# A change to a kernel

A Trainium2 kernel in raw Bass. Each change is traced through the code before it is run; then its result is given, and at the end why.

## The inputs

From the reference program:

~~~python
kernel_name = 'mk_xattn_ffn_d4_seqx_r4_09db22'
~~~

The reference program's inputs, by name, type and shape:

~~~text
x: float32 [4, 512, 256]
ctx_1024: float32 [4, 64, 256]
L0_xattn_Wq: float32 [256, 256]
L0_xattn_bq: float32 [256]
L0_xattn_Wkv: float32 [256, 512]
L0_xattn_bkv: float32 [512]
L0_xattn_Wo: float32 [256, 256]
L0_xattn_bo: float32 [256]
L0_ffn_router_w: float32 [256, 8]
L0_ffn_gate_proj: float32 [8, 256, 704]
L0_ffn_up_proj: float32 [8, 256, 704]
L0_ffn_down_proj: float32 [8, 704, 256]
L1_xattn_fm_w: float32 [16, 16]
L1_xattn_fm_b: float32 [16]
L1_xattn_fc_w: float32 [256, 512]
L1_xattn_fc_b: float32 [256]
L1_ffn_w_ln1: float32 [256]
L1_ffn_w_ln2: float32 [256]
L1_ffn_W_kvd: float32 [256, 64]
L1_ffn_W_qd: float32 [256, 64]
L1_ffn_W_ku: float32 [64, 128]
L1_ffn_W_qu: float32 [64, 128]
L1_ffn_W_vu: float32 [64, 256]
L1_ffn_W_ropeq: float32 [64, 128]
L1_ffn_W_ropek: float32 [256, 128]
L1_ffn_W_o: float32 [256, 256]
L1_ffn_Wg_s: float32 [256, 256]
L1_ffn_Wu_s: float32 [256, 256]
L1_ffn_Wd_s: float32 [256, 256]
L1_ffn_Wg_r: float32 [7, 256, 256]
L1_ffn_Wu_r: float32 [7, 256, 256]
L1_ffn_Wd_r: float32 [7, 256, 256]
L1_ffn_W_router: float32 [256, 7]
L1_ffn_routing_bias: float32 [7]
L2_ffn_w_gate: float32 [704, 256]
L2_ffn_w_up: float32 [704, 256]
L2_ffn_w_down: float32 [256, 704]
L3_xattn_w_q: float32 [256, 256]
L3_xattn_b_q: float32 [256]
L3_xattn_w_k: float32 [256, 256]
L3_xattn_b_k: float32 [256]
L3_xattn_w_v: float32 [256, 256]
L3_xattn_b_v: float32 [256]
L3_xattn_w_o: float32 [256, 256]
L3_xattn_b_o: float32 [256]
L3_ffn_Wg: float32 [256, 8]
L3_ffn_W1: float32 [8, 256, 512]
L3_ffn_W2: float32 [8, 256, 512]
L3_ffn_W3: float32 [8, 512, 256]
~~~

## The kernel

This version passes the check below. Parts that the changes do not touch are left out, as marked.

~~~python
from contextlib import ExitStack
import numpy as np
import concourse.bass as bass
from concourse import mybir
ALU = mybir.AluOpType
ACT = mybir.ActivationFunctionType
F32 = mybir.dt.float32
BF16 = mybir.dt.bfloat16
I32 = mybir.dt.int32
U32 = mybir.dt.uint32
AX_X = mybir.AxisListType.X
P = 128
B, S, D = 4, 512, 256
T = B * S // P
TB = S // P
KC = D // P
L = 64
H, HD = 16, 16
HC = H // KC
SCALE = HD ** -0.5
LAT = 64
HH = HD // 2
NE = 8
TOP = 2
LN_EPS, RMS_EPS, L2_EPS = 1e-5, 1e-5, 1e-12
ROUTED = (TOP * B * S + NE * (P - 1)) // P
SLOTS = ROUTED * P
NEG = -1.0e30
FP4_BLOCK = 16
CONST = {}
def _constants():
    p = np.arange(P)
    parts = {
        "ident": np.eye(P),
        "before": (p[:, None] < p[None, :]),
        "ones": np.ones((P, P)),
        "causal": np.where(p[:, None] >= p[None, :], 0.0, NEG),
        "head8": (p[:, None] // HD == np.arange(HC)[None, :]),
        "head4": (p[:, None] % (P // 2) // HD == np.arange(HC // 2)[None, :]),
        "parity": (p[:, None] // L == np.arange(2)[None, :]),
        "side": (p[:, None] % (2 * HD) // HD == np.arange(2)[None, :]),
# ... lines 42 to 47 stand in the diff
        "tri8": np.tile((np.arange(NE)[None, :] < np.arange(NE)[:, None]).ravel(), (P, 1)),
        "iota128": np.tile(np.arange(P), (P, 1)),
        "tiles": np.tile(np.arange(T), (P, 1)),
        "place": p[:, None],
        "iota64": np.tile(np.arange(L), (P, 1)),
    }
    r = p // H
    inv = np.float32(1.0) / np.float32(10000.0) ** (np.arange(0, HH, 2, dtype=np.float32) / np.float32(HH))
    freqs = np.arange(S, dtype=np.float32)[None, :] * inv[r % (HH // 2)][:, None].astype(np.float32)
    parts["cos"] = np.cos(freqs)
    parts["sin"] = np.sin(freqs)
    at = 0
    for k, v in parts.items():
        CONST[k] = (at, at + v.shape[1])
        at += v.shape[1]
    return np.concatenate([np.asarray(v, np.float32) for v in parts.values()], axis=1)
def positive(n):
    return not isinstance(n, int) or n > 0
def within(n, count):
    return n if isinstance(n, int) else n.with_bounds(min_val=0, max_val=count - 1)
class Semaphores:
    def __init__(self, nc, stage, tag):
        self.nc, self.tag, self.made = nc, tag, []
# ... lines 71 to 78 left out
def bcast(ap, axis, n):
    ap = ap.unsqueeze(axis)
    shape = list(ap.shape)
    shape[axis] = n
    return ap.broadcast_to(shape)
# ... lines 84 to 87 left out
def build(nc, ctx, ins, out):
    def sb(name, shape, dt=F32):
        return ctx.enter_context(nc.sbuf_tensor(name, shape, dt))
    consts = sb("consts", [P, ins["consts"].shape[1]])
    def const(k):
        return consts[:, CONST[k][0]:CONST[k][1]]
    ident, ones = const("ident"), const("ones")
# ... lines 95 to 102 left out
    ident_h = sb("ident_h", [P, P], BF16)
    causal_h = sb("causal_h", [P, P], BF16)
    before_h, ones_h = sb("before_h", [P, P], BF16), sb("ones_h", [P, P], BF16)
    x_rows = nc.dram_tensor("x_rows", [B * S, D], F32, kind="Internal").ap()
# ... lines 107 to 131 left out
    def spread(name, n):
        t = sb(f"s_{name}", [P, n])
        loads.append((t[:], ins[name].partition_broadcast(P)))
        return t
    first_weights = sb("first_weights", [P, 10 * D])
    def first_matrix(name, at, n_out):
        t = first_weights[:, at:at + KC * n_out].rearrange("p (k n) -> p k n", k=KC)
# ... lines 139 to 155 left out
    w.ku, w.qu, w.vu = rows("L1_ffn_W_ku", LAT, H * HH), rows("L1_ffn_W_qu", LAT, H * HH), rows("L1_ffn_W_vu", LAT, D)
# ... lines 157 to 159 left out
    for h in range(HC):
        at = h % 4 * 2 * HD + h // 4 * HD
# ... lines 162 to 169 left out
    with ExitStack() as st:
# ... lines 171 to 174 left out
        tp = st.enter_context(nc.psum_tensor("ctx_tp", [P, KC, B * L], F32))
        ctx_load = st.enter_context(nc.sbuf_tensor("ctx_load", [P, B * L // P, D], F32))
        with nc.Block() as block:
# ... lines 178 to 191 left out
            def _(dve):
                dve.wait_ge(loaded, 16 * FIRST)
                nc.vector.tensor_tensor(w.fm[:].rearrange("p (h d) -> p h d", d=HD), bcast(fm_rows[:], 1, HC),
                                        bcast(const("head8"), 2, HD), ALU.mult).then_inc(made, 1)
                nc.vector.tensor_copy(ident_h[:], ident).then_inc(prep, 1)
                nc.vector.tensor_copy(causal_h[:], const("causal")).then_inc(prep, 1)
                nc.vector.tensor_copy(before_h[:], const("before")).then_inc(prep, 1)
# ... lines 199 to 205 left out
                nc.vector.tensor_copy(ctxT[:].rearrange("p k b l -> p k (b l)"), tp[:]).then_inc(prep, 1)
# ... lines 207 to 216 left out
    def normalise(tag, x, xn, rms_weight=None, router=None, stats=None, stats_of_xn=None, arriving=None):
        with ExitStack() as st:
            sem = Semaphores(nc, st, tag)
            tmp = lambda n, s: st.enter_context(nc.sbuf_tensor(f"{tag}_{n}", s, F32))
            stats_done, step, rooted, xn_ready, turned, copied = (sem(n) for n in (
# ... lines 222 to 225 left out
            tp = [st.enter_context(nc.psum_tensor(f"{tag}_tp{j}", [P, KC, P], F32)) for j in range(4)]
# ... lines 227 to 231 left out
            with nc.Block() as block:
# ... lines 233 to 237 left out
                def _(dve):
# ... lines 239 to 263 left out
                    nc.vector.reciprocal(rstd[:], root[:]).then_inc(step, 1)
# ... lines 265 to 316 left out
    def cross_attention(tag, wq, wk, wv, wo, bq, bk, bv, bo, features=False, loads=()):
        SG = 2 if features else 1
        VD = HD * SG
        OC = H * VD // P
        PAIRS = H // 2
        QC, HQ = KC * SG, HC // SG
        with ExitStack() as st:
            sem = Semaphores(nc, st, tag)
            tmp = lambda n, s: st.enter_context(nc.sbuf_tensor(f"{tag}_{n}", s, F32))
            ps = lambda n, s: st.enter_context(nc.psum_tensor(f"{tag}_{n}", s, F32))
            kd = tmp("kd", [P, B, QC, HQ, L])
            vd = tmp("vd", [P, B, PAIRS, 2, VD])
            sc = [ps(f"sc{j}", [P, KC, HC * L]) for j in range(2)]
            ob = [ps(f"ob{j}", [P, H * VD]) for j in range(2)]
            qb, yb = ps("qb", [P, 4, P]), ps("yb", [P, D])
            prep = st.enter_context(ExitStack())
            tmp_p = lambda n, s: prep.enter_context(nc.sbuf_tensor(f"{tag}_{n}", s, F32))
            kT, vt, vz = tmp_p("kT", [P, QC, B, L]), tmp_p("vt", [P, B, H, VD]), tmp_p("vz", [P, B, D])
            k_made, k_done, k_spread, v_made, v_done, v_exp, v_spread = (sem(n) for n in (
                "kmade", "kdone", "kspread", "vmade", "vdone", "vexp", "vspread"))
            with nc.Block() as block:
# ... lines 338 to 359 left out
                def _(act):
                    if features:
                        act.wait_ge(k_made, 1)
                        for c in range(KC):
                            nc.scalar.activation(kT[:, 2 * c:2 * c + 2].rearrange("p g b l -> p (g b l)"), ob[c][:], ACT.Exp,
                                                 bias=w.fmb_signs[:, 0:1]).then_inc(k_done, 1)
                        for b in range(B):
                            act.wait_ge(v_done, b + 1)
                            for s in range(SG):
                                nc.scalar.activation(vt[:, b, :, s * HD:(s + 1) * HD],
                                                     vz[:, b, :].rearrange("p (h d) -> p h d", d=HD), ACT.Exp,
                                                     scale=(1.0, -1.0)[s]).then_inc(v_exp, 1)
# ... lines 372 to 412 left out
            pr = [tmp(f"pr{j}", [P, H, L]) for j in range(2)]
            pT, ho, hoT = tmp("pT", [P, PAIRS, P]), tmp("ho", [P, H, VD]), tmp("hoT", [P, OC, P])
            mx, sm = tmp("mx", [P, H]), tmp("sm", [P, H])
            rs = [tmp(f"rs{j}", [P, H]) for j in range(2)]
            q_made, q_done, sc_made, max_done, less_done, exp_done, sum_done, rec_done, pt_made, pt_half, o_made, \
                o_done, ot_made, ot_done, y_made, added = (sem(n) for n in (
# ... lines 419 to 421 left out
            with nc.Block() as block:
# ... lines 423 to 429 left out
                def _(pe):
# ... lines 431 to 466 left out
                    def values(t, j, b):
                        for half in range(2):
                            pe.wait_ge(pt_half, t * 2 + half + 1)
                            for r in range(half * 4, half * 4 + 4):
                                last = nc.tensor.matmul(ob[j][:, r * 2 * VD:(r + 1) * 2 * VD], pT[:, r, :],
                                                        vd[:, b, r].rearrange("p a d -> p (a d)"), start=True, stop=True)
                        last.then_inc(o_made, 1)
# ... lines 474 to 514 left out
                    def copy_outputs(t, j):
                        act.wait_ge(ot_made, t + 1)
                        nc.scalar.copy(hoT[:].rearrange("p c q -> p (c q)"), ob[j][:]).then_inc(ot_done, 1)
# ... lines 518 to 557 left out
                    def divide(t, j):
                        dve.wait_ge(rec_done, t + 1)
                        dve.wait_ge(o_made, t + 1)
                        nc.vector.tensor_tensor(ho[:], ob[j][:].rearrange("p (h d) -> p h d", d=VD),
                                                bcast(rs[j][:], 2, VD), ALU.mult).then_inc(o_done, 1)
# ... lines 563 to 593 left out
    def cross_attention_turned(tag, wq, wk, wv, wo, bq, bk, bv, bo, loads=()):
        ROWS = 4
        R = P // ROWS
        UT = 2
        U = UT * P
        UNITS = T // UT
        PER_B = S // U
        PAIRS = H // 2
        assert R == 2 * HD and P == 2 * L
        with ExitStack() as st:
            sem = Semaphores(nc, st, tag)
            tmp = lambda n, s: st.enter_context(nc.sbuf_tensor(f"{tag}_{n}", s, F32))
            ps = lambda n, s: st.enter_context(nc.psum_tensor(f"{tag}_{n}", s, F32))
# ... lines 607 to 609 left out
            nm = tmp("nm", [P, UT, P])
            bank = [ps(f"sc{r}", [P, 2, U]) for r in range(ROWS)]
            qb, ob, rb = (ps(n, [P, KC, U]) for n in ("qb", "ob", "rb"))
# ... lines 613 to 615 left out
            tmp_p = lambda n, s: prep.enter_context(nc.sbuf_tensor(f"{tag}_{n}", s, F32))
# ... lines 617 to 650 left out
                            nc.vector.tensor_tensor(kd[:, b, g], bcast(kT[:, g, b, :], 1, 2), bcast(const("side"), 2, L), ALU.mult)
# ... lines 652 to 657 left out
            nmT, pT, hoT = tmp("nmT", [P, U]), tmp("pT", [P, ROWS, KC, U]), tmp("hoT", [P, KC, U])
            ho, rc = tmp("ho", [P, KC, U]), tmp("rc", [P, P])
            q_made, q_done, s_made, max_done, nm_turned, nm_copied, st_made, exp_done, o_made, o_copied, sums_made, rec_done, \
                rec_spread, o_done, y_made, added = (sem(n) for n in (
                    "q", "qd", "s", "max", "nt", "nc", "st", "exp", "o", "oc", "sum", "rec", "spread", "od", "y", "added"))
            tile = lambda r: slice(r * R, (r + 1) * R)
            with nc.Block() as block:
# ... lines 665 to 671 left out
                def _(pe):
# ... lines 673 to 711 left out
                    def values(u):
                        pe.wait_ge(exp_done, (u + 1) * ROWS)
                        pe.wait_ge(nm_copied, min(u + 2, UNITS))
                        if u >= 1:
                            pe.wait_ge(o_copied, u)
                        for g in range(KC):
                            for r in range(ROWS):
                                last = nc.tensor.matmul(ob[tile(r), g, :], vd[:, u // PER_B, g * ROWS + r].rearrange("p a d -> p (a d)"),
                                                        pT[:, r, g, :], start=True, stop=True)
                        last.then_inc(o_made, 1)
                        if u >= 1:
                            pe.wait_ge(o_done, u)
                        for v in range(UT * KC):
                            t, g = v // KC, v % KC
                            for r in range(ROWS):
                                last = nc.tensor.matmul(rb[tile(r), 0, 0:P], sum_to[:, v, :], pT[:, r, g, t * P:(t + 1) * P],
                                                        start=(v == 0), stop=(v == UT * KC - 1))
                        last.then_inc(sums_made, 1)
                    def spread(u):
                        pe.wait_ge(rec_done, u + 1)
                        for v in range(UT * KC):
                            t, g = v // KC, v % KC
                            for r in range(ROWS):
                                last = nc.tensor.matmul(rb[tile(r), g, t * P:(t + 1) * P], spread_to[tile(r), v, :], rc[tile(r), :],
                                                        start=True, stop=True)
                        last.then_inc(rec_spread, 1)
# ... lines 738 to 768 left out
                def _(act):
# ... lines 770 to 776 left out
                    def copy_maxima(u):
                        act.wait_ge(nm_turned, u + 1)
                        nc.scalar.copy(nmT[:], ob[:, 0, :]).then_inc(nm_copied, 1)
                    def copy_outputs(u):
                        act.wait_ge(o_made, u + 1)
                        if u >= 1:
                            act.wait_ge(o_done, u)
                        nc.scalar.copy(ho[:], ob[:]).then_inc(o_copied, 1)
                    def exponentials(u):
                        if u >= 1:
                            act.wait_ge(sums_made, u)
                        for r in range(ROWS):
                            act.wait_ge(st_made, u * ROWS + r + 1)
                            nc.scalar.activation(pT[:, r], bank[r][:], ACT.Exp).then_inc(exp_done, 1)
# ... lines 791 to 804 left out
                def _(dve):
                    def maxima(u):
                        if u >= 1:
                            dve.wait_ge(nm_turned, u)
                        for r in range(ROWS):
                            dve.wait_ge(s_made, u * ROWS + r + 1)
                            nc.vector.tensor_reduce(nm[:, :, r * R:r * R + 2 * KC],
                                                    bank[r][:].rearrange("p t (h l) -> p t h l", l=L), AX_X, ALU.max,
                                                    negate=True).then_inc(max_done, 1)
                    def invert(u):
                        dve.wait_ge(sums_made, u + 1)
                        nc.vector.reciprocal(rc[:], rb[:, 0, 0:P]).then_inc(rec_done, 1)
                    def divide(u):
                        dve.wait_ge(rec_spread, u + 1)
                        dve.wait_ge(o_copied, u + 1)
                        if u >= 1:
                            dve.wait_ge(y_made, u)
                        nc.vector.tensor_tensor(hoT[:], rb[:], ho[:], ALU.mult).then_inc(o_done, 1)
                    def add(u):
                        dve.wait_ge(y_made, u + 1)
# ... lines 825 to 846 left out
    def latent_attention(tag, x):
# ... lines 848 to 850 left out
        with ExitStack() as st:
            sem = Semaphores(nc, st, tag)
            tmp = lambda n, s: st.enter_context(nc.sbuf_tensor(f"{tag}_{n}", s, F32))
            ps = lambda n, s: st.enter_context(nc.psum_tensor(f"{tag}_{n}", s, F32))
# ... lines 855 to 858 left out
            def load_stacks(sp, o):
                for n, order in enumerate((K_PARTS, Q_PARTS)):
                    for g, part in enumerate(order):
                        sp.dma_start(stack[n][g * HD:(g + 1) * HD, (o % 2) * HC:(o % 2 + 1) * HC, :],
                                     parts[n, part, o // KC, :, o % KC * HC:(o % KC + 1) * HC, :]).then_inc(stack_in, 16)
# ... lines 864 to 874 left out
            with ExitStack() as s2:
                sem2 = Semaphores(nc, s2, f"{tag}p")
                ps2 = lambda n, s: s2.enter_context(nc.psum_tensor(f"{tag}p_{n}", s, F32))
                tmp2 = lambda n, s: s2.enter_context(nc.sbuf_tensor(f"{tag}p_{n}", s, F32))
# ... lines 879 to 882 left out
                split_step = sem2("split_step")
                split_done = [sem2(f"split_{n}") for n in "kq"]
                stored = [[sem2(f"stored_{n}{j}") for j in range(2)] for n in "kq"]
# ... lines 886 to 888 left out
                lat_made, lat_done, kx_made, kr_made, qx_made, qr_made, plain_made, cos_k, sin_k, cos_q, sin_q, k_done, \
                    q_done, v_made, v_done = (sem2(n) for n in ("lat", "latd", "kx", "kr", "qx", "qr", "pl", "ck", "sk", "cq",
                                                                "sq", "k", "q", "v", "vd"))
                PLAIN, ROPE = 0, 1
                with nc.Block() as block:
                    @block.tensor
                    def _(pe):
# ... lines 896 to 927 left out
                        with pe.Fori(1, B) as b:
# ... lines 929 to 931 left out
                    def _(act):
                        with act.Fori(0, B) as b:
                            for n in range(2):
                                act.wait_ge(lat_made, b * 2 + n + 1)
                                nc.scalar.copy(lat[n][:], lp[n][0:LAT, :]).then_inc(lat_done, 1)
                            act.wait_ge(v_made, b + 1)
                            nc.scalar.copy(va[:, bass.ts(b, TB), :, :].rearrange("p t h d -> p t (h d)"), vp[:])\
                                .then_inc(v_done, 1)
                    @block.vector
                    def _(dve):
                        def rotate(b):
                            dve.wait_ge(kx_made, b + 1)
                            nc.vector.tensor_tensor(t1[0], pa[0][:], const("cos"), ALU.mult).then_inc(cos_k, 1)
                            dve.wait_ge(kr_made, b + 1)
                            nc.vector.tensor_tensor(t2[0], pr_[0][:], const("sin"), ALU.mult).then_inc(sin_k, 1)
                            dve.wait_ge(qx_made, b + 1)
                            nc.vector.tensor_tensor(t1[1], pa[1][:], const("cos"), ALU.mult).then_inc(cos_q, 1)
                            dve.wait_ge(qr_made, b + 1)
                            nc.vector.tensor_tensor(t2[1], pr_[1][:], const("sin"), ALU.mult).then_inc(sin_q, 1)
# ... lines 951 to 976 left out
                        with dve.Fori(0, B) as b:
# ... lines 978 to 981 left out
                    def _(pool):
                        with pool.Fori(0, B) as b:
                            for n, (both, done) in enumerate(((sin_k, k_done), (sin_q, q_done))):
# ... lines 985 to 994 left out
                            for n in range(2):
                                sp.wait_ge(split_done[n], o + 2)
                                sp.dma_start(rows[n, o], split[n][:, o % 2, :, :]).then_inc(stored[n][o % 2], 16)
                            if o == 3:
                                for n in range(2):
                                    for kind in range(2):
                                        sp.wait_ge(stored[n][kind], 32)
                                load_stacks(sp, 0)
                        for n in range(2):
                            for kind in range(2):
                                sp.wait_ge(stored[n][kind], 16 * (B + 1))
            weights.close()
            yT = xnT
            SIDE = 4
            TILE = P // SIDE
            assert HC == 2 * SIDE and TILE == 2 * HD
            BLOCKS = TB * (TB + 1) // 2
            room = xn[:].rearrange("p t d -> p (t d)")
            pr = room[:, 0:2 * BLOCKS * P].rearrange("p (j c) -> p j c", j=2)
            vz = room[:, 2 * BLOCKS * P:2 * BLOCKS * P + TB * HC * TILE].rearrange("p (k h c) -> p k h c", k=TB, h=HC)
            with ExitStack() as s2:
                sem2 = Semaphores(nc, s2, f"{tag}a")
                ps2 = lambda n, s: s2.enter_context(nc.psum_tensor(f"{tag}a_{n}", s, F32))
# ... lines 1018 to 1092 stand in the diff
                                if not (first and h == 0):
                                    act.wait_ge(t_made, n * 3)
# ... lines 1095 to 1190 stand in the diff
                        chunk(0, first=True)
                        with pe.Fori(1, CHUNKS - 1) as o:
# ... lines 1193 to 1198 stand in the diff
            sem = Semaphores(nc, st, tag)
            BANKS = 4
            op = [st.enter_context(nc.psum_tensor(f"{tag}_op{j}", [P, D], F32)) for j in range(BANKS)]
            made, added = sem("made"), sem("added")
            with nc.Block() as block:
                @block.tensor
                def _(pe):
                    for t in range(T):
                        if t >= BANKS:
                            pe.wait_ge(added, t - BANKS + 1)
                        for k in range(KC):
                            last = nc.tensor.matmul(op[t % BANKS][:], yT[:, k, t * P:(t + 1) * P], wo[:, k, :], start=(k == 0),
                                                    stop=(k == KC - 1))
                        last.then_inc(made, 1)
                @block.vector
                def _(dve):
                    for t in range(T):
                        dve.wait_ge(made, t + 1)
                        nc.vector.tensor_tensor(x[:, t, :], op[t % BANKS][:], x[:, t, :], ALU.add).then_inc(added, 1)
                        if t:
                            dve.wait_ge(added, t)
                            nc.vector.bn_stats(st6[:, t - 1, :], x[:, t - 1, :])
                    dve.wait_ge(added, T)
                    nc.vector.bn_stats(st6[:, T - 1, :], x[:, T - 1, :])
    def experts(tag, layer, x, wr, w_gate, w_up, w_down, F, rms_weight=None, shared=None, bias=None, outer=None,
# ... lines 1224 to 1228 left out
        with ExitStack() as st:
# ... lines 1230 to 1234 left out
            with ExitStack() as s2:
                lp = s2.enter_context(nc.psum_tensor(f"{tag}_lp", [P, T, NE], F32))
                normalise(f"{tag}n", x, xn, rms_weight, (lp, wr, E), st6)
                route(tag, lp, E, wt, slot, owner, token, bias, x, outer)
# ... lines 1239 to 1241 left out
            with ExitStack() as s2:
# ... lines 1243 to 1248 left out
                with nc.Block() as block:
                    if beside is not None:
# ... lines 1251 to 1254 left out
                        def _(act):
                            beside.copy(act)
                    @block.gpsimd
                    def _(pool):
                        if beside is not None:
                            beside.clear(pool)
                        for n in range(T * TOP):
                            if n >= RING:
                                pool.wait_ge(used, n - RING + 1)
                            pool.indirect_dma_start(got[:, n % RING, :], None, y_slots[0:NB * P, :], bass.IndirectOffsetOnAxis(
# ... lines 1265 to 1284 left out
    def shared_expert(tag, w_gate, w_up, w_down, F, into):
        FC = F // P
        with ExitStack() as st:
            sem = Semaphores(nc, st, tag)
            tmp = lambda n, s: st.enter_context(nc.sbuf_tensor(f"{tag}_{n}", s, F32))
            ps = lambda n, s: st.enter_context(nc.psum_tensor(f"{tag}_{n}", s, F32))
# ... lines 1291 to 1293 left out
            loaded, gate_made, up_made, sg_done, h_done, y_made, added = (sem(n) for n in (
                "loaded", "gate", "up", "sg", "h", "y", "added"))
            with nc.Block() as block:
# ... lines 1297 to 1301 left out
                def _(pe):
# ... lines 1303 to 1315 left out
                    def down(b):
                        pe.wait_ge(h_done, b + 1)
                        for g in range(2):
                            if b:
                                pe.wait_ge(added, b * 2 + g - 1)
                            for t in range(2):
                                for f in range(FC):
                                    at = (g * 2 + t) * P
                                    last = nc.tensor.matmul(yp[g][:, t, :], hT[b % 2][:, f, at:at + P], wd[:, f, :],
                                                            start=(f == 0), stop=(f == FC - 1))
                            last.then_inc(y_made, 1)
# ... lines 1327 to 1343 left out
                def _(dve):
                    def hidden(b):
                        dve.wait_ge(sg_done, b + 1)
                        dve.wait_ge(up_made, b + 1)
                        if b >= 2:
                            dve.wait_ge(y_made, b * 2 - 2)
# ... lines 1350 to 1352 left out
                    def add(b):
                        for g in range(2):
                            dve.wait_ge(y_made, b * 2 + g + 1)
# ... lines 1356 to 1362 left out
    def route(tag, lp, E, wt, slot, owner, token, bias, x, outer):
        NB = ROUTED
        with ExitStack() as st:
            sem = Semaphores(nc, st, f"{tag}r")
            tmp = lambda n, s, dt=F32: st.enter_context(nc.sbuf_tensor(f"{tag}r_{n}", s, dt))
            ps = lambda n, s: st.enter_context(nc.psum_tensor(f"{tag}r_{n}", s, F32))
# ... lines 1369 to 1373 left out
            cnt, over, nb, part, first = tmp("cnt", [P, NE]), tmp("over", [P, NE, T]), tmp("nb", [P, NE]), \
# ... lines 1375 to 1377 left out
            rank, count = ps("rank", [P, T, NE]), ps("count", [P, NE])
            place_i, place, at_i, at = ([tmp(f"{n}{k}", [P, T], dt) for k in range(TOP)] for n, dt in (
# ... lines 1380 to 1386 left out
            lg_done, prob_done, max_done, idx_done, step, ranked, counted, weighed = (sem(n) for n in (
                "lgd", "prob", "max", "idx", "step", "rank", "count", "wt"))
            with nc.Block() as block:
# ... lines 1390 to 1419 left out
                def _(act):
# ... lines 1421 to 1423 left out
                    else:
                        act.wait_ge(weighed, 1)
                        for k in range(TOP):
                            nc.scalar.activation(wt[k][:], diff[:], ACT.Sigmoid, scale=(1.0, -1.0)[k]).then_inc(weighed, 1)
                @block.vector
                def _(dve):
                    if E < NE:
                        nc.vector.memset(lg[:], NEG).then_inc(lg_done, 1)
                    if bias is not None:
                        nc.vector.tensor_tensor(lb[:, :, 0:E], lp[:, :, 0:E], bcast(bias[:], 1, T), ALU.add).then_inc(lg_done, 1)
# ... lines 1434 to 1437 left out
                    for t in range(T):
                        nc.vector.max(m8[:, t, :], lg[:, t, :]).then_inc(max_done, 1)
# ... lines 1440 to 1519 left out
    def blocks(tag, w_gate, w_up, w_down, F, NB, experts_n, owner, token):
# ... lines 1521 to 1526 left out
        with ExitStack() as st:
            sem = Semaphores(nc, st, f"{tag}b")
            tmp = lambda n, s: st.enter_context(nc.sbuf_tensor(f"{tag}b_{n}", s, F32))
            ps = lambda n, s: st.enter_context(nc.psum_tensor(f"{tag}b_{n}", s, F32))
# ... lines 1531 to 1542 left out
            before = list(blocks_before)
            blocks_before[0] += NB // 2 + 1
            blocks_before[1] += NB // 2
            x_turned, x_copied, gate_made, up_made, sg_done, h_done, y_made, y_copied = (
# ... lines 1547 to 1704 left out
    def nearest_context(tag):
        with ExitStack() as st:
            sem = Semaphores(nc, st, tag)
            tmp = lambda n, s, dt=F32: st.enter_context(nc.sbuf_tensor(f"{tag}_{n}", s, dt))
            ps = lambda n, s: st.enter_context(nc.psum_tensor(f"{tag}_{n}", s, F32))
# ... lines 1710 to 1822 left out
        for dst, src, n, (am, sc, rc, a, mg), result, before in jobs:
# ... lines 1824 to 1827 left out
        for am, sc, rc, a, mg, src, dst, result, before in parts:
            nc.vector.tensor_reduce(am, src, AX_X, ALU.max, apply_absolute_value=True).then_inc(done, 1)
        for j, (am, sc, rc, a, mg, src, dst, result, before) in enumerate(parts):
            after(j, 1)
            nc.vector.tensor_scalar(rc, am, SIXTH_UP, 1e-12, ALU.mult, ALU.max).then_inc(done, 1)
        for am, sc, rc, a, mg, src, dst, result, before in parts:
# ... lines 1834 to 1836 left out
        for j, (am, sc, rc, a, mg, src, dst, result, before) in enumerate(parts):
            after(j, 2)
            nc.vector.reciprocal(rc, rc).then_inc(done, 1)
        for j, (am, sc, rc, a, mg, src, dst, result, before) in enumerate(parts):
            after(j, 4)
            nc.vector.tensor_tensor(v3(a), src, bcast(rc, 2, FP4_BLOCK), ALU.mult).then_inc(done, 1)
        for j, (am, sc, rc, a, mg, src, dst, result, before) in enumerate(parts):
            after(j, 5)
            nc.vector.tensor_scalar(mg.bitcast(U32), a.bitcast(U32), EXPONENT, None, ALU.bitwise_and).then_inc(done, 1)
        for j, (am, sc, rc, a, mg, src, dst, result, before) in enumerate(parts):
            after(j, 6)
            nc.vector.tensor_scalar(mg, mg, 1.0, HALVES_OF_ONE, ALU.max, ALU.mult).then_inc(done, 1)
        for j, (am, sc, rc, a, mg, src, dst, result, before) in enumerate(parts):
            after(j, 7)
            nc.vector.tensor_tensor(a, a, mg, ALU.add).then_inc(done, 1)
        for j, (am, sc, rc, a, mg, src, dst, result, before) in enumerate(parts):
            after(j, 8)
            nc.vector.tensor_tensor(a, a, mg, ALU.subtract).then_inc(done, 1)
        for j, (am, sc, rc, a, mg, src, dst, result, before) in enumerate(parts):
# ... lines 1856 to 1859 left out
        dst, src, n, (am, sc, rc, a, mg), result, before = job
# ... lines 1861 to 1882 left out
                sem(n) for n in ("clr", "ld", "q", "qd", "t", "tc"))
# ... lines 1884 to 1932 left out
        def copy(self, act):
            for n, (m, parts, dst) in enumerate(self.stage_jobs()):
                act.wait_ge(self.turned, n + 1)
                nc.scalar.copy(dst, self.tp[n % 2][0:dst.shape[0], 0:dst.shape[1]]).then_inc(self.copied, 1)
    def fp4_feed_forward(tag, F, weights):
# ... lines 1938 to 1940 left out
        with ExitStack() as st:
            sem = Semaphores(nc, st, tag)
            tmp = lambda n, s: st.enter_context(nc.sbuf_tensor(f"{tag}_{n}", s, F32))
            ps = lambda n, s: st.enter_context(nc.psum_tensor(f"{tag}_{n}", s, F32))
# ... lines 1945 to 2150 left out
~~~

## The check

Each version is built for the chip and then run in the instruction-level simulator with its race detector on. The run must end, and the outputs must be finite and agree with the reference within bounds. A version can fail by a data race, a semaphore race, a deadlock, NaN or inf, wrong values, a read of memory that it has not written, or a refusal by the build. The simulator fills memory that was never written with NaN and refuses most reads of bytes that still belong to an earlier tile.

## Change 1, to the kernel above

~~~diff
--- before.py
+++ after.py
@@ -42,6 +42,10 @@
         "pick": (p[:, None] % (2 * HD) == np.arange(2 * KC)[None, :]),
         "sumto": (np.arange(2 * HD)[None, None, :] % 8 == 2 * np.arange(4)[None, :, None] + p[:, None, None] // L).reshape(P, -1),
         "spread": ((p[:, None, None] % 32) == 2 * np.arange(4)[None, :, None] + np.arange(2 * HD)[None, None, :] // HD).reshape(P, -1),
+        "gather": ((p[:, None, None] % 32 == HD * (np.arange(8)[None, :, None] < 4))
+                   & (np.arange(2 * HD)[None, None, :] % 8 == np.arange(8)[None, :, None])).reshape(P, -1),
+        "expand": ((p[:, None, None] % 32 == np.arange(8)[None, :, None])
+                   & (np.arange(2 * HD)[None, None, :] // HD == np.arange(8)[None, :, None] // 4)).reshape(P, -1),
         "iota8": np.tile(np.arange(NE), (P, 1)),
         "full": np.tile(np.arange(T) * P, (P, 1)),
         "iotab": np.tile(np.arange(ROUTED), (P, 1)),
@@ -1018,75 +1022,92 @@
                 tmp2 = lambda n, s: s2.enter_context(nc.sbuf_tensor(f"{tag}a_{n}", s, F32))
                 of_query = [slice(q * (q + 1) // 2 * P, (q + 1) * (q + 2) // 2 * P) for q in range(TB)]
                 key_at = [sum(TB - j for j in range(k)) for k in range(TB)]
+                ORDER = (3, 1, 2, 0)
                 nm = tmp2("nm", [P, TB])
-                sums, rc = tmp2("sums", [P, 2, TB]), tmp2("rc", [P, 2, TB])
+                rc = tmp2("rc", [P, P])
                 pT4 = tmp2("pT", [P, SIDE, BLOCKS, P])
                 more = first_weights[:].rearrange("p (j c d) -> p j c d", j=2, d=P)
                 pT = [pT4[:, 0], pT4[:, 1], pT4[:, 2], pT4[:, 3], more[:, 0], more[:, 1], pT4[:, 2], pT4[:, 3]]
-                sc = [ps2(f"sc{q}", [P, S]) for q in range(TB)]
+                bank = [ps2(f"sc{n}", [P, S]) for n in range(3)]
+                sc = {3: bank[0][:], 2: bank[1][:, 0:3 * P], 0: bank[1][:, 3 * P:], 1: bank[2][:, 0:2 * P]}
                 GROUPS = [[0], [1], [2, 3]]
                 tp = [ps2(f"tp{n}", [P, TB, P]) for n in range(len(GROUPS))]
-                ob = ps2("ob", [P, S])
-                sc_made, max_done, exp_done, rec_done, scaled, t_made, even_copied, odd_copied, cleared, v_laid, v_used, \
-                    y_copied = (sem2(n) for n in (
-                        "sc", "max", "exp", "rec", "scaled", "t", "tce", "tco", "clr", "vl", "vu", "y"))
+                ob = [ps2(f"ob{n}", [P, S]) for n in range(2)]
+                ho = [const("cos"), const("sin")]
+                gather_to, expand_to = (const(n).rearrange("p (n j c) -> p n j c", n=2, c=TILE) for n in ("gather", "expand"))
+                tile = lambda i: slice(i * TILE, (i + 1) * TILE)
+                sc_made, max_done, exp_done, t_made, cleared, v_laid, v_used, ho_copied, sums_made, rec_done, spread_made, \
+                    scaled, y_made = (sem2(n) for n in (
+                        "sc", "max", "exp", "t", "clr", "vl", "vu", "ho", "sums", "rec", "spread", "scaled", "y"))
+                copied = [sem2(f"tc{g}") for g in range(len(GROUPS))]
                 HEADS, CHUNKS = B * H, B * KC
                 def values_free(o, h):
                     side, i = h // SIDE, h % SIDE
                     return o * 2 + side + (1 if i < 2 else 2)
+                def made_at(n, q):
+                    return n * 3 + {3: 1, 1: 2, 2: 3, 0: 3}[q]
                 with nc.Block() as block:
                     @block.sync
                     def _(sp):
                         for o in range(1, CHUNKS):
                             if o >= 2:
-                                sp.wait_ge(sc_made, (o - 1) * HC * TB)
+                                sp.wait_ge(sc_made, (o - 1) * HC * 3)
                             sp.wait_ge(stack_in, o * STACKED)
                             load_stacks(sp, o)
                     @block.vector
                     def _(dve):
                         def maxima(n):
-                            for m, q in enumerate(reversed(range(TB))):
-                                dve.wait_ge(sc_made, n * TB + m + 1)
-                                nc.vector.tensor_reduce(nm[:, q:q + 1], sc[q][:, 0:(q + 1) * P], AX_X, ALU.max,
-                                                        negate=True).then_inc(max_done, 1)
-                        def invert(n, j):
-                            for m, q in enumerate(reversed(range(TB))):
-                                dve.wait_ge(exp_done, n * TB + m + 1)
-                                nc.vector.reciprocal(rc[:, j, q:q + 1], sums[:, j, q:q + 1]).then_inc(rec_done, 1)
+                            for q in ORDER:
+                                dve.wait_ge(sc_made, made_at(n, q))
+                                nc.vector.tensor_reduce(nm[:, q:q + 1], sc[q], AX_X, ALU.max, negate=True).then_inc(max_done, 1)
                         def copy(n, o, h):
                             dve.wait_ge(v_used, values_free(o, h))
-                            for g in (2, 1):
-                                dve.wait_ge(t_made, n * 3 + 3 - g)
-                                at = key_at[GROUPS[g][0]]
-                                last = nc.vector.tensor_copy(pT[h][:, at:at + 3, :], tp[g][:, 0:3, :])
-                            last.then_inc(odd_copied, 1)
-                        def chunk(o, last=False):
+                            dve.wait_ge(t_made, n * 3 + 1)
+                            nc.vector.tensor_copy(pT[h][:, key_at[2]:key_at[2] + 3, :], tp[2][:, 0:3, :]).then_inc(copied[2], 1)
+                        def invert(o):
+                            dve.wait_ge(sums_made, o + 1)
+                            nc.vector.reciprocal(rc[:], ob[0][:, 0:P]).then_inc(rec_done, 1)
+                        def divide(o):
+                            dve.wait_ge(spread_made, o + 1)
+                            for side in range(2):
+                                nc.vector.tensor_tensor(ho[side], ob[1 - side][:], ho[side], ALU.mult).then_inc(scaled, 1)
+                        def chunk(o, first=False, last=False):
                             for h in range(HC):
                                 n = o * HC + h
                                 if not (last and h == HC - 1):
                                     maxima(n + 1)
-                                    invert(n + 1, (h + 1) % 2)
                                 copy(n, o, h)
-                        nc.vector.memset(vz, 0.0).then_inc(cleared, 1)
+                                if not first:
+                                    if h == 3:
+                                        invert(o - 1)
+                                    if h == 4:
+                                        divide(o - 1)
+                        nc.vector.memset(vz, 1.0).then_inc(cleared, 1)
                         maxima(0)
-                        invert(0, 0)
-                        with dve.Fori(0, CHUNKS - 1) as o:
+                        chunk(0, first=True)
+                        with dve.Fori(1, CHUNKS - 1) as o:
                             chunk(o)
                         chunk(CHUNKS - 1, last=True)
+                        invert(CHUNKS - 1)
+                        divide(CHUNKS - 1)
                     @block.scalar
                     def _(act):
                         def probabilities(n, j):
-                            for m, q in enumerate(reversed(range(TB))):
+                            for m, q in enumerate(ORDER):
                                 act.wait_ge(max_done, n * TB + m + 1)
-                                nc.scalar.activation(pr[:, j, of_query[q]], sc[q][:, 0:(q + 1) * P], ACT.Exp,
-                                                     bias=nm[:, q:q + 1], accum_out=sums[:, j, q:q + 1]).then_inc(exp_done, 1)
+                                nc.scalar.activation(pr[:, j, of_query[q]], sc[q], ACT.Exp, bias=nm[:, q:q + 1])\
+                                    .then_inc(exp_done, 1)
                         def copy(n, o, h):
                             act.wait_ge(v_used, values_free(o, h))
-                            act.wait_ge(t_made, n * 3 + 3)
-                            nc.scalar.copy(pT[h][:, 0:TB, :], tp[0][:]).then_inc(even_copied, 1)
-                        def copy_outputs(o, at):
-                            act.wait_ge(v_used, o * 2 + 4)
-                            nc.scalar.copy(yT[:, at[0], at[1]], ob[:]).then_inc(y_copied, 1)
+                            for g, count in ((1, TB - 1), (0, TB)):
+                                act.wait_ge(t_made, n * 3 + 3 - g)
+                                nc.scalar.copy(pT[h][:, key_at[g]:key_at[g] + count, :], tp[g][:, 0:count, :])\
+                                    .then_inc(copied[g], 1)
+                        def copy_outputs(o, side):
+                            act.wait_ge(v_used, o * 2 + 3 + side)
+                            if positive(o):
+                                act.wait_ge(y_made, o)
+                            nc.scalar.copy(ho[side], ob[side][:]).then_inc(ho_copied, 1)
                         def chunk(o, first=False, last=False):
                             for h in range(HC):
                                 n = o * HC + h
@@ -1095,96 +1116,115 @@
                                 if not (last and h == HC - 1):
                                     probabilities(n + 1, (h + 1) % 2)
                                 copy(n, o, h)
-                                if h == 2 and not first:
-                                    before = o - 1
-                                    copy_outputs(before, (before & 1, bass.ts(before >> 1, S)))
+                                if h == 1 and not first:
+                                    copy_outputs(o - 1, 1)
+                                if h == 5:
+                                    copy_outputs(o, 0)
                         act.preload_act_table(ACT.Exp)
                         probabilities(0, 0)
                         chunk(0, first=True)
                         with act.Fori(1, CHUNKS - 1) as o:
                             chunk(o)
                         chunk(CHUNKS - 1, last=True)
-                        copy_outputs(CHUNKS - 1, (KC - 1, slice((B - 1) * S, B * S)))
+                        copy_outputs(CHUNKS - 1, 1)
                     @block.gpsimd
                     def _(pool):
-                        def scale(n, j):
-                            for m, q in enumerate(reversed(range(TB))):
-                                pool.wait_ge(rec_done, n * TB + m + 1)
-                                of = pr[:, j, of_query[q]].unsqueeze(1)
-                                nc.gpsimd.tensor_tensor(of, of, bcast(rc[:, j, q:q + 1], 2, (q + 1) * P), ALU.mult)\
-                                    .then_inc(scaled, 1)
                         def lay_values(o, side):
                             heads = bass.ds((o & 1) * HC + side * SIDE, SIDE)
                             tiles = bass.ts(within(o >> 1, B), TB)
                             nc.gpsimd.tensor_copy(vz[:, :, side * SIDE:(side + 1) * SIDE, side * HD:(side + 1) * HD],
                                                   va[:, tiles, heads, :]).then_inc(v_laid, 1)
+                        def join(o, at):
+                            pool.wait_ge(scaled, o * 2 + 2)
+                            nc.gpsimd.tensor_tensor(yT[:, at[0], at[1]], ho[0], ho[1], ALU.add)\
+                                .then_inc(y_made, 1)
                         def chunk(o, first=False, last=False):
-                            for h in range(HC):
-                                n = o * HC + h
-                                if not (last and h >= HC - 2):
-                                    scale(n + 2, h % 2)
-                                if h == 2 and not first:
-                                    pool.wait_ge(v_used, o * 2 + 2)
-                                    lay_values(o, 1)
-                                if h == HC - 2 and not last:
-                                    pool.wait_ge(v_used, o * 2 + 3)
-                                    lay_values(o + 1, 0)
-                        scale(0, 0)
+                            if not first:
+                                pool.wait_ge(v_used, o * 2 + 2)
+                                lay_values(o, 1)
+                                before = o - 1
+                                join(before, (before & 1, bass.ts(before >> 1, S)))
+                            if not last:
+                                pool.wait_ge(v_used, o * 2 + 3)
+                                lay_values(o + 1, 0)
                         pool.wait_ge(cleared, 1)
                         for side in range(2):
                             lay_values(0, side)
-                        scale(1, 1)
                         chunk(0, first=True)
                         with pool.Fori(1, CHUNKS - 1) as o:
                             chunk(o)
                         chunk(CHUNKS - 1, last=True)
+                        join(CHUNKS - 1, (KC - 1, slice((B - 1) * S, B * S)))
                     @block.tensor
                     def _(pe):
                         def scores(n):
                             pe.wait_ge(stack_in, STACKED)
                             pe.wait_ge(stack_in, (n >> 3) * STACKED + STACKED)
                             of_head = lambda m: stack[m][:, n & 15, :]
-                            for m, q in enumerate(reversed(range(TB))):
+                            for q, freed in ((3, 1), (1, 2), (2, 4), (0, 4)):
                                 if positive(n):
-                                    pe.wait_ge(exp_done, (n - 1) * TB + m + 1)
-                                nc.tensor.matmul(sc[q][:, 0:(q + 1) * P], of_head(1)[:, q * P:(q + 1) * P],
-                                                 of_head(0)[:, 0:(q + 1) * P], start=True, stop=False)
-                                nc.tensor.matmul(sc[q][:, q * P:(q + 1) * P], ident_h[:], causal_h[:], start=False,
-                                                 stop=True).then_inc(sc_made, 1)
+                                    pe.wait_ge(exp_done, (n - 1) * TB + freed)
+                                nc.tensor.matmul(sc[q], of_head(1)[:, q * P:(q + 1) * P], of_head(0)[:, 0:(q + 1) * P],
+                                                 start=True, stop=False)
+                                last = nc.tensor.matmul(sc[q][:, q * P:(q + 1) * P], ident_h[:], causal_h[:], start=False, stop=True)
+                                if q != 2:
+                                    last.then_inc(sc_made, 1)
                         def turn(n, j):
-                            for m, q in enumerate(reversed(range(TB))):
-                                pe.wait_ge(scaled, n * TB + m + 1)
+                            for m, q in enumerate(ORDER):
+                                pe.wait_ge(exp_done, n * TB + m + 1)
                                 for k in reversed(range(q + 1)):
                                     g = min(k, 2)
-                                    if positive(n):
-                                        pe.wait_ge(even_copied if g == 0 else odd_copied, n)
+                                    if positive(n) and m == 0:
+                                        pe.wait_ge(copied[g], n)
                                     at = of_query[q].start + k * P
                                     last = nc.tensor.transpose(tp[g][:, q - k + (TB - 2 if k == TB - 1 else 0), :],
                                                                pr[:, j, at:at + P], ident)
-                                if q <= 2:
-                                    last.then_inc(t_made, 1)
+                                    if (q, k) in ((2, 2), (2, 1), (0, 0)):
+                                        last.then_inc(t_made, 1)
                         def values(o, side):
                             pe.wait_ge(v_laid, o * 2 + side + 1)
-                            pe.wait_ge(even_copied, o * HC + (side + 1) * SIDE)
-                            pe.wait_ge(odd_copied, o * HC + (side + 1) * SIDE)
+                            for g in range(len(GROUPS)):
+                                pe.wait_ge(copied[g], o * HC + (side + 1) * SIDE)
+                            if positive(o):
+                                pe.wait_ge(scaled, o * 2)
                             for k in range(TB):
                                 for i in range(SIDE):
                                     h = side * SIDE + i
-                                    last = nc.tensor.matmul(ob[i * TILE:(i + 1) * TILE, k * P:], vz[:, k, h, :],
+                                    last = nc.tensor.matmul(ob[side][tile(i), k * P:], vz[:, k, h, :],
                                                             pT[h][:, key_at[k]:key_at[k] + TB - k, :],
-                                                            start=(side == 0 and k == 0), stop=(side == 1 and k == TB - 1))
+                                                            start=(k == 0), stop=(k == TB - 1))
                             last.then_inc(v_used, 1)
+                        def gather_sums(o):
+                            pe.wait_ge(ho_copied, o * 2 + 2)
+                            for v in range(2 * TB):
+                                side, j = v // TB, v % TB
+                                for i in range(SIDE):
+                                    last = nc.tensor.matmul(ob[0][tile(i), 0:P], gather_to[tile(i), side, j, :],
+                                                            ho[side][tile(i), j * P:(j + 1) * P],
+                                                            start=(v == 0), stop=(v == 2 * TB - 1))
+                            last.then_inc(sums_made, 1)
+                        def spread(o):
+                            pe.wait_ge(rec_done, o + 1)
+                            for side in range(2):
+                                for j in range(TB):
+                                    for i in range(SIDE):
+                                        last = nc.tensor.matmul(ob[1 - side][tile(i), j * P:(j + 1) * P], expand_to[tile(i), side, j, :],
+                                                                rc[tile(i), :], start=True, stop=True)
+                            last.then_inc(spread_made, 1)
                         def chunk(o, first=False, last=False):
                             for h in range(HC):
                                 n = o * HC + h
                                 if not (last and h == HC - 1):
                                     scores(n + 1)
                                 turn(n, h % 2)
-                                if h == 1 and not first:
-                                    values(o - 1, 1)
+                                if not first:
+                                    if h == 1:
+                                        values(o - 1, 1)
+                                    if h == 2:
+                                        gather_sums(o - 1)
+                                    if h == 3:
+                                        spread(o - 1)
                                 if h == SIDE + 1:
-                                    if not first:
-                                        pe.wait_ge(y_copied, o)
                                     values(o, 0)
                         pe.sem_inc(v_used, 2)
                         scores(0)
@@ -1193,6 +1233,8 @@
                             chunk(o)
                         chunk(CHUNKS - 1, last=True)
                         values(CHUNKS - 1, 1)
+                        gather_sums(CHUNKS - 1)
+                        spread(CHUNKS - 1)
             project_tokens(f"{tag}o", yT, w.o1, x)
     def project_tokens(tag, yT, wo, x):
         with ExitStack() as st:
~~~

### Trace

1. The hunks, in order.
- Constants: `gather` and `expand`, each [128, 8·32], are added to `consts`.
- Allocations: `sums` goes and `rc` becomes [P, P]. The four `sc` banks become three, and `ob` becomes two. `ho` aliases `const("cos")` and `const("sin")`. New semaphores: `copied[0..2]`, `ho_copied`, `sums_made`, `spread_made`, `y_made`.
- SP: the `sc_made` wait counts 3 per head.
- DVE: `maxima` runs in `ORDER`; `copy` takes group 2 only; `invert` and `divide` are per chunk; `vz` is set to 1.0.
- ACT: no `accum_out`; it copies groups 1 and 0; `copy_outputs` writes `ho[side]`.
- Pool: `scale` is removed and `join` writes `yT`.
- PE: new waits in `scores`, `turn` and `values`; `gather_sums` and `spread` are added.

2. Space and operands. PSUM holds 3 `bank`, 3 `tp` and 2 `ob`, each 512 fp32, so 8 banks of 8. SBUF grows by 512 columns in `consts` and about 128 in `rc`; the total cannot be formed. `join` on GpSimd touches SBUF only. `divide` has one PSUM input. `cos` and `sin` are read by `rotate` in the earlier block only, among the printed lines.

3. Scores. `sc_made` rises after q = 3, 1, 0, which matches `made_at` (1, 2, 3, 3). Does bank 1 break accumulation? PE issues q=2 start, q=2 mask, q=0 start, q=0 mask, so the first group is closed before the second `start=True`. `exp_done` counts q = 3, 1, 2, 0 as 1..4, so `freed` 1, 2, 4, 4 covers each bank's last reader. SP at o=2 waits `sc_made` ≥ 24, the scores of heads 0..7.

4. Can DVE and ACT meet in bank 1? `maxima` reads `sc[2]` = `bank[1][:, 0:384]`, increments `max_done` to 4n+3, then reads `sc[0]` = `bank[1][:, 384:]`. Its only wait there is `sc_made` ≥ 3n+3, already met for q=2. ACT's third activation, m=2 and q=2, waits `max_done` ≥ 4n+3 and reads `sc[2]`. For n=0: DVE's reduce of `sc[0]` and ACT's Exp of `sc[2]` both become free once `max_done` reaches 3. No wait makes the Exp follow `max_done` ≥ 4, and none makes the reduce follow `exp_done` ≥ 3. Both cover all 128 partitions of bank 1. The Trainium skill, PSUM — Partial Sum Buffer, states that two engines on one bank × quadrant at once raise `PSUM_COLLISION`, reads against reads and disjoint columns included. In the passing code each q had its own bank, with the Exp after that bank's reduce. This is an unordered pair on one bank, for every head from 0 to 63.

5. Transposes. `t_made` rises at (2,2), (2,1), (0,0). `tp[2]` is written by (3,3), (3,2), (2,2); `tp[1]` by (3,1), (1,1), (2,1); `tp[0]` last by (0,0). DVE waits 3n+1, ACT waits 3n+2 for g=1 and 3n+3 for g=0, which agree. At m=0 the loop k = 3, 2, 1, 0 waits `copied[g]` ≥ n for all three groups before their first write.

6. Row tiles in `gather_sums` and `spread`. `gather_to[tile(i), ...]` and `ho[side][tile(i), ...]` start at partition 32i, so consecutive matmuls come from different row tiles. Their outputs `ob[0][tile(i), ...]` share a bank in different quadrants. The same skill page quotes the vendor that row tiles may not use one bank at once, and its measurement concerns one bank × quadrant. Here the quadrants differ, so this is a lesser suspicion and stays open.

7. `ob` ownership. `values(o, side)` writes `ob[side]` after `scaled` ≥ 2o, which is `divide(o-1)`. `v_used` starts at 2 and reads 2o+3+side after `values(o, side)`, matching `copy_outputs`. `gather_sums(o)` overwrites `ob[0]` after `ho_copied` ≥ 2o+2, which covers both copies. `spread` waits `rec_done`, so `invert` has read `ob[0]`. `divide` waits `spread_made`, which also follows the gather's reads of `ho`.

8. `ho` and `yT`. `copy_outputs(o, ·)` waits `y_made` ≥ o, which is `join(o-1)`, the last reader. `join(o)` waits `scaled` ≥ 2o+2. `rc` is rewritten by `invert(o+1)` after `divide(o)` waited on `spread_made`. These are ordered.

9. Deadlock, chunk o=1. PE at h=1 runs `values(0,1)`, which needs `v_laid` ≥ 2, met in the prologue. ACT at h=1 runs `copy_outputs(0,1)` with `v_used` ≥ 4. PE at h=2 gathers. PE at h=3 runs `spread(0)` and needs `invert(0)`, which DVE issues at h=3 after `copy(11)`; that needs `turn(11)`, issued before `spread`. DVE at h=4 divides, Pool joins, and ACT at h=5 waits `y_made` ≥ 1 and `v_used` ≥ 5, from `values(1,0)` after `turn(13)`. `copy` at h=2 needs `v_used` ≥ 2o+2, from h=1. In the last chunk the tail runs `values(7,1)`, copy, gather, invert, spread, divide and join in a chain. No cycle appears.

10. Values. With `vz` at 1.0, side 0 has values in rows 0..15 of each tile and sums in rows 16..31; side 1 is the reverse. `gather` picks row 16 for v<4 and row 0 for v≥4, into columns with c%8 = v. Every row of `ob[0][:, 0:P]` then holds a positive sum, so the reciprocal is finite. `expand` takes row v to columns with c//16 = side and gives zero elsewhere, which cancels the sum rows. `divide` reads `ob[1 - side]`, where `spread` wrote it. The several `start=True` writes in `spread` clear bits and leave data. The arithmetic agrees with the old normalisation.

11. `nm` and `pr` reuse. `maxima(n+1)` writes `nm[:, q]` after `scores(n+1)`, which waited for that q's Exp of head n. The write of `pr[:, j]` follows `act.wait_ge(t_made, n * 3)`. With `scale` removed, `turn` waits on `exp_done` directly, with the right count. Pool's `lay_values` keeps its `v_used` waits.

12. Weighing. The counts, the chain and the arithmetic hold. The fault in step 4 is a missing order on every schedule: nothing separates the VectorE read of `sc[0]` from the ScalarE read of `sc[2]` in bank 1, starting at head 0. Whether the race detector counts two readers in one bank, the Trainium skill does not say, though the check lists PSUM bank conflicts and the hardware rule includes this pair. The row-tile writes of step 6 come later and are only possible. The forecast is a PSUM bank conflict on `bank[1]`.

Verdict before the run: it fails with a data race (chance of passing: 40 in 100).

### Result

The version failed with a data race.

~~~text
PsumBankConflict: PSUM bank conflict (core 0): Activation READ(l1a_sc1) and the earlier DVE READ(l1a_sc1) both use PSUM bank 1, partitions 0-31, and nothing orders them: the earlier instruction is DVE instruction #789 and engine Activation is only synchronized with DVE instructions through #788.
Prior Instruction I-4534 : DVE TensorReduce wait:S[l1a_sc]>=3 out=[dt.float32@l1a_nm_set:[[4, 128], [1, 1]]] in=[dt.float32@l1a_sc1_set+384:[[512, 128], [1, 128]]] op=AluOpType.max axis=AxisListType.X negate=True  update:S[l1a_max]++1
Current Instruction I-4915 : ACT Activation wait:S[l1a_max]>=3 out=[dt.float32@xn_set+384:[[4096, 128], [1, 384]]] in=[dt.float32@l1a_sc1_set:[[512, 128], [1, 384]], dt.float32@l1a_nm_set+2:[[4, 128], [1, 1]], 1, 0] func=ActivationFunctionType.Exp  update:S[l1a_exp]++1
~~~

## Trying a fix

Step 4 found it: the DVE `TensorReduce` (#789, `sc[0]`, `l1a_sc1` from 384) is unordered with the Activation on `sc[2]`, whose `max>=3` reaches only #788. The repair must make that Exp wait for head n's fourth maximum, `n * TB + TB`.

~~~diff
--- before.py
+++ after.py
@@ -1095,5 +1095,5 @@
                         def probabilities(n, j):
                             for m, q in enumerate(ORDER):
-                                act.wait_ge(max_done, n * TB + m + 1)
+                                act.wait_ge(max_done, n * TB + (TB if q == 2 else m + 1))
                                 nc.scalar.activation(pr[:, j, of_query[q]], sc[q], ACT.Exp, bias=nm[:, q:q + 1])\
                                     .then_inc(exp_done, 1)
~~~

With `max_done` at 4n+4 before the Exp of q=2, both reduces on `bank[1]` have ended. The next head's reduces there follow `exp_done` 4n+4 through PE, so the order holds both ways. DVE's fourth reduce needs only `sc_made` 3n+3, so no cycle arises. A fault in the later sums, spread or join phases could still show; their counts agree on recount, which favours a pass. Chance of passing: 85 in 100.

The patched version passed the check.

The run confirms that waiting for head n's fourth maximum clears the conflict; the patched version was not run on a chip. This cures the fault and keeps the whole change. It gives up the overlap of the q=2 Exp with the reduce of `sc[0]`. "The repair must make that Exp wait" is too strong: a wait before that reduce for `exp_done` ≥ 4n+3 would also order the pair; no run tested it.

## Why change 1 failed

The rule comes from the Trainium skill, PSUM — Partial Sum Buffer: two engines may not use one bank × quadrant at once, even two readers on disjoint columns. Before the change each q had its own bank, so the per-q maximum that an Exp waited for covered that bank's VectorE reduce. By that page a chip is harmed whenever the two reads overlap: `PSUM_COLLISION`, status 1004, and mostly wrong data (not run on a chip).

The trace in hindsight. Step 4 decided it, with the right pair, bank and count. One clause of step 12 is false: the printed check does not list PSUM bank conflicts. It lists a data race, and the result reports the conflict as one.

The message settles the doubt of step 12: the detector counts two readers in one bank. The second suspicion, step 6, concerns row-tile matmuls in `gather_sums` and `spread` that write different quadrants of one bank. The patched version keeps those matmuls as they were and passed, so the check does not object to them; this settles nothing about the chip. Step 2's reuse of `cos` and `sin` as `ho` rested on left-out lines, as its "among the printed lines" marks; the patched version keeps that reuse too, and passed.

To carry over. When a change packs two PSUM tiles into one bank, recount every TensorE, VectorE and ScalarE wait per bank, not per tile: any two accesses to one bank × quadrant by two different engines of these three must be ordered through waits, one way or the other, even two reads of disjoint columns.
